# A change to a kernel

A Trainium2 kernel in raw Bass. Each change is traced through the code before it is run; then its result is given, and at the end why.

## The inputs

From the reference program:

~~~python
kernel_name = 'mk_gnn_ffn_d4_gnn_r32_24a8f5'
~~~

The reference program's inputs, by name, type and shape:

~~~text
x: float32 [3125, 256]
src: int32 [50000]
dst: int32 [50000]
edge_attr_64: float32 [50000, 64]
L0_gnn_W_fc: float32 [256, 256]
L0_gnn_W_e: float32 [64, 256]
L0_gnn_attn_h: float32 [8, 32]
L0_gnn_attn_e: float32 [8, 32]
L0_gnn_attn_t: float32 [8, 32]
L0_gnn_bias: float32 [8, 32]
L0_ffn_Wr: float32 [256, 8]
L0_ffn_br: float32 [8]
L0_ffn_W1: float32 [8, 256, 256]
L0_ffn_b1: float32 [8, 256]
L0_ffn_g1: float32 [8, 256]
L0_ffn_be1: float32 [8, 256]
L0_ffn_m1: float32 [8, 256]
L0_ffn_v1: float32 [8, 256]
L0_ffn_W2: float32 [8, 256, 256]
L0_ffn_b2: float32 [8, 256]
L0_ffn_g2: float32 [8, 256]
L0_ffn_be2: float32 [8, 256]
L0_ffn_m2: float32 [8, 256]
L0_ffn_v2: float32 [8, 256]
L0_ffn_Wo: float32 [8, 256, 256]
L0_ffn_bo: float32 [8, 256]
L1_gnn_Wq: float32 [256, 256]
L1_gnn_bq: float32 [256]
L1_gnn_Wk: float32 [256, 256]
L1_gnn_bk: float32 [256]
L1_gnn_Wv: float32 [256, 256]
L1_gnn_bv: float32 [256]
L1_gnn_Ws: float32 [256, 256]
L1_gnn_bs: float32 [256]
L1_gnn_Wl: float32 [3, 256, 256]
L1_gnn_bl: float32 [3, 256]
L1_gnn_Wr: float32 [3, 256, 256]
L1_gnn_gamma: float32 [3, 256]
L1_gnn_beta: float32 [3, 256]
L1_gnn_alpha_res: float32 []
L1_ffn_Wg: float32 [256, 8]
L1_ffn_bg: float32 [8]
L1_ffn_bias: float32 [8]
L1_ffn_W1: float32 [8, 256, 512]
L1_ffn_b1: float32 [8, 512]
L1_ffn_W2: float32 [8, 512, 256]
L1_ffn_b2: float32 [8, 256]
L2_gnn_W: float32 [256, 256]
L2_gnn_att_src: float32 [4, 64]
L2_gnn_att_dst: float32 [4, 64]
L2_gnn_bias: float32 [256]
L2_ffn_router_w: float32 [8, 256]
L2_ffn_w1: float32 [8, 256, 256]
L2_ffn_b1: float32 [8, 256]
L2_ffn_w2: float32 [8, 256, 256]
L2_ffn_b2: float32 [8, 256]
L3_gnn_W_in: float32 [256, 256]
L3_gnn_b_in: float32 [256]
L3_gnn_W_u0: float32 [320, 256]
L3_gnn_b_u0: float32 [256]
L3_gnn_W_u1: float32 [320, 256]
L3_gnn_b_u1: float32 [256]
L3_gnn_W_ro: float32 [256, 256]
L3_gnn_b_ro: float32 [256]
L3_ffn_W_fx: float32 [256, 512]
L3_ffn_b_fx: float32 [512]
L3_ffn_W_x: float32 [256, 512]
L3_ffn_b_x: float32 [512]
L3_ffn_W_slice: float32 [64, 64]
L3_ffn_b_slice: float32 [64]
L3_ffn_W_q: float32 [64, 64]
L3_ffn_W_k: float32 [64, 64]
L3_ffn_W_v: float32 [64, 64]
L3_ffn_W_out: float32 [512, 256]
L3_ffn_b_out: float32 [256]
L3_ffn_temperature: float32 [1, 8, 1, 1]
~~~

## The kernel

This version passes the check below. Parts that the changes do not touch are left out, as marked.

~~~python
from contextlib import ExitStack
import numpy as np
import concourse.bass as bass
from concourse import mybir
ALU = mybir.AluOpType
ACT = mybir.ActivationFunctionType
F32 = mybir.dt.float32
BF16 = mybir.dt.bfloat16
I32 = mybir.dt.int32
U32 = mybir.dt.uint32
AX_X = mybir.AxisListType.X
ds = bass.ds
P = 128
N = 3125
NT = -(-N // P)
NP_ = NT * P
E = 50000
D = 256
KD = D // P
EA = 64
STEPS = 416
GROUPS = 4
SPG = STEPS // GROUPS
SLOTS = STEPS * P
ROWS = -(-E // P) + 1
# ... lines 26 to 28 left out
NE = 8
CH = 5
TOK = CH * P
assert STEPS >= ROWS - 1 + NT - 1 and NT % CH == 0
# ... lines 33 to 40 stand in the diff
        self.eng, self.sem, self.at = eng, sem, start
    def then(self, ins):
        ins.then_inc(self.sem, 1)
        self.at = self.at + 1
        return ins
    def wait(self):
        self.eng.wait_ge(self.sem, self.at)
    def link(self, ins):
        self.then(ins)
        self.wait()
# ... lines 51 to 55 left out
    def sem(self, name):
        s = self.nc.alloc_semaphore(name + "_" + str(self.nc.next_id()))
        self.sems.append(s)
        return s
    def sb(self, name, shape, dt):
        return self.ctx.enter_context(self.nc.sbuf_tensor(name + "_" + str(self.nc.next_id()), shape, dt))
    def ps(self, name, shape, dt=F32):
        return self.ctx.enter_context(self.nc.psum_tensor(name + "_" + str(self.nc.next_id()), shape, dt))
# ... lines 64 to 70 left out
def edge_steps(nc, g):
    with Phase(nc) as ph:
        sb, ps, sem = ph.sb, ph.ps, ph.sem
# ... lines 74 to 77 left out
        ones = sb("ones", [P, P], F32)
# ... lines 79 to 82 left out
        rows = sb("rows", [P, 2, NT], F32)
        span = sb("span", [P, NT], F32)
        nst = sb("nst", [P, NT], F32)
        cum = sb("cum", [P, NT], F32)
        first = sb("first", [P, NT], F32)
        base = sb("base", [P, NT + 1], F32)
# ... lines 89 to 97 left out
        zero_rows = sb("zero_rows", [P, D], F32)
        cnt_ps = ps("cnt_ps", [P, NT + 1])
        loaded, consts, counted, summed, done, own, stored, gown = (
            sem(x) for x in ("loaded", "consts", "counted", "summed", "done", "own", "stored", "gown"))
        with nc.Block() as block:
            @block.sync
            def _(sp):
                sp.dma_start(dst_i[:], g.ins["dst_grid"]).then_inc(loaded, 16)
                sp.wait_ge(done, 1)
                with nc.allow_non_contiguous_dma("step tables of 4-byte elements"):
                    sp.dma_start(g.row_dram.rearrange("(g p) -> p g", g=GROUPS), g.row_b[:]).then_inc(stored, 16)
                    sp.dma_start(g.tile_dram.rearrange("(g p) -> p g", g=GROUPS), tile_i[:]).then_inc(stored, 16)
                sp.wait_ge(stored, 32)
                sp.dma_start(g.row_row[:], g.row_dram.rearrange("(a n) -> a n", a=1)).then_inc(stored, 16)
# ... lines 112 to 118 stand in the diff
                o.then(nc.gpsimd.memset(ones[:], 1.0))
                o.then(nc.gpsimd.memset(g.ident[:], 0.0))
                o.then(nc.gpsimd.memset(g.identb[:], 0.0))
# ... lines 122 to 131 left out
            def _(dve):
                o = Order(dve, own)
                v = nc.vector
                dve.wait_ge(loaded, 16)
# ... lines 136 to 166 left out
            def _(pe):
                pe.wait_ge(counted, 1)
                nc.tensor.matmul(cnt_ps[:], ones[0:ER, :], cnt[:], start=True, stop=True).then_inc(summed, 1)
def slot_tables(nc, g):
    with Phase(nc) as ph:
        sb, ps, sem = ph.sb, ph.ps, ph.sem
# ... lines 173 to 180 left out
        cut = sb("cut", [SPG, GROUPS, P], BF16)
# ... lines 182 to 184 left out
        turned = ps("turned", [P, 2, 512])
        loaded, own, tabbed, turn, taken, sent, sames, fr, loc_out = (sem(x) for x in (
            "loaded", "own", "tabbed", "turn", "taken", "sent", "sames", "fr", "loc_out"))
# ... lines 188 to 190 left out
            def _(pool):
                for q in range(GROUPS):
                    nc.gpsimd.indirect_dma_start(
                        out=ids_i[:, q, :, :].rearrange("p c l -> p (c l)"), out_offset=None, in_=g.ins["ids"],
                        in_offset=bass.IndirectOffsetOnAxis(ap=g.row_b[:, q:q + 1], axis=0)).then_inc(loaded, 16)
# ... lines 196 to 261 left out
def by_partition(ap):
    return ap.rearrange("(k p) c -> p k c", p=P)
# ... lines 264 to 270 left out
def node_rows(nc, g, srcs, w_drams, cols, bias, sinks, ln=False, xn=None, xt=None, relu_add=None):
    S = len(srcs)
# ... lines 273 to 277 left out
        sb, ps, sem = ph.sb, ph.ps, ph.sem
        w = sb("w", [P, S, KD, max(cols, 8)], F32)
        brow = sb("brow", [P, max(cols, 8)], F32)
        rows = sb("rows", [P, 2 * CH, D], F32) if ln and xn is None else None
# ... lines 282 to 287 left out
        ps_t = ps("ps_t", [P, 4, 512])
        ps_o = ps("ps_o", [P, 4, 512])
        w_in, own, rows_set, var_set, std_set, turned, taken, multiplied, summed, evacuated, stored = (sem(x) for x in (
            "w_in", "own", "rows_set", "var_set", "std_set", "turned", "taken", "multiplied", "summed", "evacuated", "stored"))
        loads = 16 * (len(w_drams) + (1 if bias is not None else 0))
# ... lines 293 to 423 left out
def loaded(nc, engine, row, at, n, top):
    _, values = nc.values_load_multi_w_load_instructions(
        row[0:1, ds(at, n)], engines=(engine,), min_val=0, max_val=top,
        skip_runtime_bounds_check_because="the step tables are clamped to this range where they are made")
    return values
class Ring:
    def __init__(self, nc, ph, g, name, width):
        self.nc, self.g = nc, g
        self.rows = ph.sb(f"{name}_rows", [P, W, width], F32)
        self.got = [ph.sem(f"{name}_got{b}") for b in range(Q)]
    def program(self, pool, table, used, at, kept=None):
        for n in range(STEPS // Q):
            if n >= Q:
                pool.wait_ge(used, at(n - Q))
                if kept is not None:
                    pool.wait_ge(kept[n % Q], 16 * (n // Q))
            for j in range(Q):
                self.nc.gpsimd.indirect_dma_start(
                    out=self.rows[:, (n % Q) * Q + j, :], out_offset=None, in_=table,
                    in_offset=bass.IndirectOffsetOnAxis(ap=self.g.src_a[:, n * Q + j:n * Q + j + 1], axis=0)
                ).then_inc(self.got[n % Q], 16)
def edge_sum(nc, g, table, acc, extra, heads=0):
    X = extra.shape[2] if extra is not None else 0
    C = D + X
    with Phase(nc) as ph:
        sb, ps, sem = ph.sb, ph.ps, ph.sem
# ... lines 450 to 465 stand in the diff
                    b = n % Q
                    if n >= Q:
                        sp.wait_ge(msg_set, n - Q + 1)
                    sp.dma_start(ring.rows[:, b * Q:(b + 1) * Q, :].rearrange("p j d -> p (j d)"), g.slot_rows[n]
                                 ).then_inc(ring.got[b], 16)
            @block.vector
            def _(dve):
                v = nc.vector
                v.memset(acc[:, :, 0:C], 0.0).then_inc(zeroed, 1)
                v.memset(odd[:], 0.0).then_inc(zeroed, 1)
                dve.wait_ge(zeroed, 2)
                dve.sem_inc(added, 8)
                def prepare(i, b):
# ... lines 479 to 491 stand in the diff
                        n = b * Q + j
                        dve.wait_ge(summed, i * W + n + 9)
                        dve.wait_ge(added, i * W + n + 7)
                        to = (odd if j % 2 else acc)[:, ds(tiles[j], 1), 0:C].rearrange("p a c -> p (a c)")
# ... lines 496 to 507 stand in the diff
                dve.wait_ge(added, STEPS + 8)
# ... lines 509 to 520 stand in the diff
                with nc.tensor.Fori(0, LOOPS) as i:
                    for b in range(Q):
                        pe.wait_ge(sel_set, i * Q + b + 1)
                        if X:
                            pe.wait_ge(extra_set, i * Q + b + 1)
                            pe.wait_ge(msg_set, i * Q + b + 1)
                        else:
                            pe.wait_ge(ring.got[b], i * share + share)
                        for j in range(Q):
                            n = b * Q + j
                            rhs = msg[:, b % 2, j, :] if X else ring.rows[:, n, :]
                            pe.wait_ge(added, i * W + n + 1)
                            nc.tensor.matmul(ps_a[:, n % 8, 0:C], sel[:, b % 2, j, :], rhs, start=True, stop=True).then_inc(summed, 1)
def edge_logits(nc, g, table, width, node_cols, logits, value0, key0, second=None, attr_w=None, dot_scale=None):
    C = node_cols.shape[2]
    H = logits.shape[2]
    with Phase(nc) as ph:
        sb, ps, sem = ph.sb, ph.ps, ph.sem
        ring = Ring(nc, ph, g, "logit", width)
# ... lines 540 to 548 left out
        sel_set, made, read, own = (sem(x) for x in ("sel_set", "made", "read", "own"))
# ... lines 550 to 555 left out
            def _(pool):
                ring.program(pool, table, read, lambda n: n + 3, kept)
# ... lines 558 to 571 left out
            def _(act):
                for n in range(STEPS // Q):
                    b = n % Q
                    act.wait_ge(ring.got[b], (n // Q) * 64 + 64)
                    act.dma_start(g.slot_rows[n].rearrange("p (j d) -> p j d", d=D),
                                  ring.rows[:, b * Q:(b + 1) * Q, value0:value0 + D]).then_inc(kept[b], 16)
                for b in range(Q):
                    act.wait_ge(kept[b], LOOPS * 16)
# ... lines 580 to 608 left out
                def body(i, more):
                    for b in range(Q):
                        if b + 1 < Q:
                            select(i, b + 1)
                        elif more:
                            select(i + 1, 0)
                        combine(i, b)
# ... lines 616 to 636 left out
def segment_max(nc, g, logits, maxima, H):
    C = {8: 16, 4: 32, 1: 104}[H]
    CH_, L = C * H, STEPS // C
    S = L * P
    B4 = -(-L // 4)
    with Phase(nc) as ph:
        sb, ps, sem = ph.sb, ph.ps, ph.sem
        lp = sb("lp", [P, L, C, H], F32)
        lt = sb("lt", [CH_, S], F32)
        cut = sb("cut", [CH_, S + 1], BF16)
# ... lines 647 to 650 left out
        over = sb("over", [1, 2, H, C], F32)
# ... lines 652 to 654 left out
        ps_c = ps("ps_c", [P, 512])
        ps_s = ps("ps_s", [P, 512])
        cut_in, own, laid, turned, kept, ended, lined, carried, begun, topped, back, taken = (sem(x) for x in (
            "cut_in", "own", "laid", "turned", "kept", "ended", "lined", "carried", "begun", "topped", "back", "taken"))
        with nc.Block() as block:
            @block.sync
            def _(sp):
                for c in range(C):
                    at = g.cut_slots[c * S:c * S + S + 1]
                    sp.dma_start(cut[c * H:(c + 1) * H, :], at.partition_broadcast(H)).then_inc(cut_in, 16)
                sp.wait_ge(cut_in, 16 * C)
# ... lines 666 to 734 left out
def bulk(nc, steps, loads=()):
    with Phase(nc) as ph:
        turn, loaded = ph.sem("turn"), ph.sem("loaded")
        with nc.Block() as block:
            @block.sync
            def _(sp):
                for out, in_ in loads:
                    sp.dma_start(out, in_).then_inc(loaded, 16)
                if loads:
                    sp.wait_ge(loaded, 16 * len(loads))
            @block.vector
            def _(dve):
                if loads:
                    dve.wait_ge(loaded, 16 * len(loads))
                for n, (who, make) in enumerate(steps):
                    if who == "v":
                        if n:
                            dve.wait_ge(turn, n)
                        make(nc.vector).then_inc(turn, 1)
            @block.scalar
            def _(act):
                if loads:
                    act.wait_ge(loaded, 16 * len(loads))
                for n, (who, make) in enumerate(steps):
                    if who == "a":
                        if n:
                            act.wait_ge(turn, n)
                        make(nc.scalar).then_inc(turn, 1)
def experts(nc, g, xt, hidden, w_last, b_last, wts):
    L = len(hidden)
    dims = [D] + [h[0].shape[2] for h in hidden] + [w_last.shape[2]]
    HF = TOK // 2
    order = []
# ... lines 768 to 773 left out
    at = {k: n for n, k in enumerate(inner)}
# ... lines 775 to 778 left out
        sb, ps, sem = ph.sb, ph.ps, ph.sem
        ws = [sb(f"w{l}", [P, NE, dims[l] // P, dims[l + 1]], F32) for l in range(L + 1)]
        hid = [sb(f"hid{l}", [P, 2, dims[l + 1] // P, TOK], F32) for l in range(L)]
        b_out = sb("b_out", [P, NE, D], F32)
        wc = sb("wc", [P, CH, NE], F32)
        part = sb("part", [P, CH, D], F32)
        shift = sb("shift", [P, CH, D], F32)
        y = sb("y", [P, CH, D], F32)
        ps_h = ps("ps_h", [P, 4, 512])
        ps_y = ps("ps_y", [P, 4, 512])
        w_in = [sem(f"w_in{e}") for e in range(NE)]
        b_in, made, shaped, made_y, added, stored, wc_in, own, shifted = (sem(x) for x in (
            "b_in", "made", "shaped", "made_y", "added", "stored", "wc_in", "own", "shifted"))
        with nc.Block() as block:
            @block.sync
            def _(sp):
                for e in range(NE):
                    for l in range(L + 1):
                        wd = hidden[l][0] if l < L else w_last
                        sp.dma_start(ws[l][:, e, :, :], by_partition(wd[e])).then_inc(w_in[e], 16)
                for e in range(NE):
                    sp.dma_start(b_out[:, e, :], b_last[e].partition_broadcast(P)).then_inc(b_in, 16)
                for e in range(NE):
                    sp.wait_ge(w_in[e], 16 * (L + 1))
# ... lines 803 to 894 left out
            def _(sp):
                for to, of in pairs:
                    sp.dma_start(to, of).then_inc(out, 16)
                sp.wait_ge(out, 16 * len(pairs))
# ... lines 899 to 902 left out
        sb = ph.sb
# ... lines 904 to 926 left out
        edge_sum(nc, g, None, acc, logits, heads=8)
        bias = sb("bias", [P, D], F32)
# ... lines 929 to 939 left out
    bc = lambda a: a.unsqueeze(2).broadcast_to([P, NT, NE])
# ... lines 941 to 946 left out
def ffn0(nc, g):
    with Phase(nc) as ph:
        sb = ph.sb
        xt = sb("xt", [P, KD, NP_], F32)
        w = sb("w", [P, NT, NE], F32)
        top, tot = sb("top", [P, NT], F32), sb("tot", [P, NT], F32)
        vec = [sb(f"vec{q}", [P, 5, NE, KD], F32) for q in range(2)]
        node_rows(nc, g, [g.x], [(g.ins["L0_ffn_Wr"], 0, 0)], NE, g.ins["L0_ffn_br"], [(0, NE, w, None)], ln=True, xt=xt)
        steps = softmax8(w[:], top[:], tot[:])
# ... lines 956 to 962 left out
                      ("v", lambda v, b=b, ga=ga: v.tensor_mul(b, b, ga)),
                      ("v", lambda v, b=b, be=be: v.tensor_add(b, b, be))]
        bulk(nc, steps, loads=[(vec[q][:], (g.ins["L0_ffn_vec1"], g.ins["L0_ffn_vec2"])[q]) for q in range(2)])
# ... lines 966 to 978 stand in the diff
        steps = [("v", lambda v: v.tensor_copy(iota[:], g.lane[:, 0:NE]))]
        for r in rows:
            steps.append(("v", lambda v, r=r: v.tensor_tensor(w[:], w[:], across(r[:]), ALU.add)))
        def largest(of, top, hot):
            return [("v", lambda v: v.tensor_reduce(top[:], of, AX_X, ALU.max)),
                    ("v", lambda v: v.tensor_tensor(eq[:], of, bc(top[:]), ALU.is_lt)),
                    ("v", lambda v: v.tensor_scalar(eq[:], eq[:], 100.0, None, ALU.mult)),
                    ("v", lambda v: v.tensor_tensor(eq[:], eq[:], across(iota[:]), ALU.add)),
                    ("v", lambda v: v.tensor_reduce(idx[:], eq[:], AX_X, ALU.min)),
                    ("v", lambda v: v.tensor_tensor(hot[:], across(iota[:]), bc(idx[:]), ALU.is_equal))]
# ... lines 989 to 1004 stand in the diff
        h = sb("h", [P, NT, D], F32)
        acc = sb("acc", [P, NT, AC], F32)
        extra = sb("extra", [P, STEPS, 2], F32)
        with Phase(nc) as p2:
# ... lines 1009 to 1011 left out
            with Phase(nc) as p3:
                k = p3.sb("k", [P, NT, D], F32)
                v_ = acc[:, :, 0:D]
                node_rows(nc, g, [g.x], [(g.ins["L1_gnn_Wq"], 0, 0), (g.ins["L1_gnn_Wk"], 0, D), (g.ins["L1_gnn_Wv"], 0, 2 * D), (g.ins["L1_gnn_Ws"], 0, 3 * D)],
                          4 * D, g.ins["L1_gnn_b"], [(0, D, q, None), (D, 2 * D, k, g.tab_kv[:, 0:D]), (2 * D, 3 * D, v_, g.tab_kv[:, D:2 * D]), (3 * D, 4 * D, h, None)],
                          ln=True)
# ... lines 1018 to 1022 left out
        edge_sum(nc, g, None, acc, extra, heads=1)
# ... lines 1024 to 1029 left out
        rows = lambda a: a.unsqueeze(1).broadcast_to([P, NT, D])
        bulk(nc, [("v", lambda v: v.tensor_scalar(den, den, 1e-20, None, ALU.max)),
# ... lines 1032 to 1040 left out
             loads=[(al[:, 0:1], row_bc(g.ins["L1_gnn_alpha_res"])), (gam[:].rearrange("p l d -> p (l d)"), row_bc(g.ins["L1_gnn_gamma"])),
# ... lines 1042 to 1049 left out
                      ("v", lambda v: v.tensor_scalar(h[:], h[:], al[:, 1:2], None, ALU.mult)),
                      ("v", lambda v: v.scalar_tensor_tensor(h[:], z[:], al[:, 0:1], h[:], ALU.mult, ALU.add)),
                      ("v", lambda v: v.tensor_scalar(h[:], h[:], 0.0, None, ALU.max))])
        bulk(nc, [("v", lambda v: v.tensor_add(g.x[:], g.x[:], h[:]))])
# ... lines 1054 to 1066 stand in the diff
        hw = sb("hw", [P, NT, D], F32)
        cols = sb("cols", [P, NT, 8], F32)
        a_s = sb("a_s", [P, NT, 4], F32)
        extra = sb("extra", [P, STEPS, 9], F32)
        adst, loop = cols[:, :, 0:4], cols[:, :, 4:8]
        with Phase(nc) as p2:
# ... lines 1073 to 1075 left out
            bulk(nc, head_dots(hw[:], ats[:], tmp[:], a_s[:], 4) + head_dots(hw[:], atd[:], tmp[:], adst, 4) + [
                ("v", lambda v: v.tensor_add(loop, a_s[:], adst)),
                ("v", lambda v: v.scalar_tensor_tensor(loop, loop, 0.2, loop, ALU.mult, ALU.max))],
                loads=[(ats[:], row_bc(g.ins["L2_gnn_att_src"])), (atd[:], row_bc(g.ins["L2_gnn_att_dst"]))])
# ... lines 1080 to 1093 left out
        edge_sum(nc, g, None, acc, extra, heads=4)
        bias = sb("bias", [P, D], F32)
        none = sb("none", [P, NT, 1], F32)
        feat, den, shf, has = acc[:, :, 0:D], acc[:, :, D:D + 4], acc[:, :, D + 4:D + 8], acc[:, :, D + 8:D + 9]
        own = lambda a: a.rearrange("p t (h d) -> p t h d", h=4)
        wide = lambda a: a.unsqueeze(3).broadcast_to([P, NT, 4, 64])
        end = sb("end", [P, NT, 1], F32)
        bulk(nc, [("v", lambda v: v.tensor_scalar(none[:], has, 0.5, None, ALU.is_lt)),
# ... lines 1102 to 1112 left out
                  ("v", lambda v: v.tensor_tensor(own(feat), own(feat), wide(den), ALU.mult)),
                  ("v", lambda v: v.tensor_add(g.x[:], g.x[:], feat)),
                  ("v", lambda v: v.tensor_tensor(g.x[:], g.x[:], bias[:].unsqueeze(1).broadcast_to([P, NT, D]), ALU.add))],
             loads=[(bias[:], row_bc(g.ins["L2_gnn_bias"]))])
# ... lines 1117 to 1130 stand in the diff
        ring = Ring(nc, ph, g, "max", D)
        w = sb("w", [EA, D], F32)
        att = sb("att", [EA, W, P], F32)
        same = sb("same", [P, Q, GP], BF16)
        msg = sb("msg", [P, W, D], F32)
        run = sb("run", [P, Q, KD, GP], F32)
        back = sb("back", [P, W, D], F32)
        ps_e = ps("ps_e", [P, 2, 512])
        ps_t = ps("ps_t", [P, 2, KD, 512])
# ... lines 1140 to 1142 left out
        stored = [sem(f"stored{b}") for b in range(Q)]
        w_in, zeroed, made, mixed, turned, ran, returned, taken = (sem(x) for x in (
            "w_in", "zeroed", "made", "mixed", "turned", "ran", "returned", "taken"))
        with nc.Block() as block:
            @block.gpsimd
            def _(pool):
                ring.program(pool, table, mixed, lambda n: 2 * n + 4)
            @block.sync
            def _(sp):
                sp.dma_start(w[:], w_dram).then_inc(w_in, 16)
# ... lines 1153 to 1177 left out
                def turn(i, b):
                    pe.wait_ge(ran, i * 8 + 2 * b + 6)
                    pe.wait_ge(mixed, i * 8 + 2 * b + 4)
                    for c in range(KD):
                        for j in range(Q):
                            ins = t.transpose(ps_t[:, b % 2, c, j * P:(j + 1) * P], msg[:, b * Q + j, c * P:(c + 1) * P], g.ident[:])
                        ins.then_inc(turned, 1)
# ... lines 1185 to 1266 left out
        sb, sem = ph.sb, ph.sem
        top = sb("top", [P, NT, D], F32)
        found = [sem(f"found{q}") for q in range(CH)]
        added = sem("added")
        with nc.Block() as block:
            @block.gpsimd
            def _(pool):
                for n in range(NT):
                    nc.gpsimd.indirect_dma_start(
                        out=top[:, n, :], out_offset=None, in_=g.seg_rows,
                        in_offset=bass.IndirectOffsetOnAxis(ap=g.seg_end[:, n:n + 1], axis=0)).then_inc(found[n // CH], 16)
            @block.vector
            def _(dve):
                for q in range(CH):
                    dve.wait_ge(found[q], CH * 16)
                    at = hv[:, q * CH:(q + 1) * CH, :]
                    nc.vector.tensor_tensor(at, at, top[:, q * CH:(q + 1) * CH, :], ALU.add).then_inc(added, 1)
def gnn3(nc, g):
    with Phase(nc) as ph:
        sb = ph.sb
# ... lines 1287 to 1293 left out
def ffn3(nc, g):
    H, G, C = 8, 64, 64
    M = H // 2
    HF = TOK // 2
    with Phase(nc) as ph:
        sb = ph.sb
# ... lines 1300 to 1310 left out
    sb = ph.sb
    xt = sb("xt", [P, KD, NP_], F32)
# ... lines 1313 to 1318 left out
    node_rows(nc, g, [g.x], [], 0, None, [], ln=True, xt=xt)
    with Phase(nc) as p2:
        made, zed = p2.sem("made"), p2.sem("zed")
        with nc.Block() as block:
            @block.gpsimd
            def _(pool):
                nc.gpsimd.memset(wsl[:], 0.0).then_inc(zed, 1)
                nc.gpsimd.memset(tok[:], 0.0).then_inc(zed, 1)
                nc.gpsimd.iota(real[:], [[P, NT]], 0, 1, allow_small_or_imprecise_dtypes=True).then_inc(made, 1)
# ... lines 1328 to 1336 left out
        sb, ps, sem = p2.sb, p2.ps, p2.sem
# ... lines 1338 to 1342 left out
        top, tot = sb("top", [P, 2, H], F32), sb("tot", [P, 2, H], F32)
# ... lines 1344 to 1347 left out
        ps_t = ps("ps_t", [P, 1, 512])
        ps_s = ps("ps_s", [P, 2, 512])
        ones, xc_in, mid, midded, lmade, lread, zset, eset, wset, fmade, fset, tmade, ttaken, smade, sread, own = (
            sem(x) for x in ("ones", "xc_in", "mid", "midded", "lmade", "lread", "zset", "eset", "wset", "fmade", "fset",
                             "tmade", "ttaken", "smade", "sread", "own"))
# ... lines 1353 to 1460 left out
    sb, ps, sem = ph.sb, ph.ps, ph.sem
# ... lines 1462 to 1468 left out
    at = sb("at", [G, H, G], F32)
    att = sb("att", [G, H, G], F32)
    top, tot = sb("top", [G, H], F32), sb("tot", [G, H], F32)
    ost = sb("ost", [C, H, P], F32)
    pss = [ps(f"ps{n}", [P, 512]) for n in range(8)]
    w_in, own, pe_own = sem("w_in"), sem("own"), sem("pe_own")
    flat = lambda a: a.rearrange("p h g -> p (h g)")
    with nc.Block() as block:
        @block.sync
        def _(sp):
            for t, s_ in ((wq[:], g.ins["L3_ffn_W_q"]), (wk[:], g.ins["L3_ffn_W_k"]), (wv[:], g.ins["L3_ffn_W_v"]),
                          (wout[:], g.ins["L3_ffn_W_out"].rearrange("(h c) d -> c h d", c=C))):
                sp.dma_start(t, s_).then_inc(w_in, 16)
            sp.wait_ge(w_in, 64)
# ... lines 1483 to 1519 left out
        def _(act):
            act.wait_ge(own, 12)
            nc.scalar.activation(at[:], at[:], ACT.Exp).then_inc(own, 1)
# ... lines 1523 to 1554 left out
def slices_out(nc, g, ph, wt, mix, M):
    sb, ps, sem = ph.sb, ph.ps, ph.sem
    wc = sb("wc", [P, M, TOK], F32)
    bias = sb("bias", [P, D], F32)
    ps_o = ps("ps_o", [P, 4, 512])
    b_in, laid, made, added, biased = (sem(x) for x in ("b_in", "laid", "made", "added", "biased"))
    with nc.Block() as block:
        @block.sync
        def _(sp):
            sp.dma_start(bias[:], row_bc(g.ins["L3_ffn_b_out"])).then_inc(b_in, 16)
            sp.wait_ge(b_in, 16)
        @block.scalar
        def _(act):
            with nc.scalar.Fori(0, NT // CH) as i:
                act.wait_ge(made, i * CH)
                nc.scalar.activation(wc[:], wt[:, :, ds(i * TOK, TOK)], ACT.Copy).then_inc(laid, 1)
        @block.tensor
        def _(pe):
            with nc.tensor.Fori(0, NT // CH) as i:
                pe.wait_ge(laid, i + 1)
                for t in range(CH):
                    pe.wait_ge(added, i * CH + max(t - 3, 0))
                    for m in range(M):
                        ins = nc.tensor.matmul(ps_o[:, t % 4, 0:D], wc[:, m, t * P:(t + 1) * P], mix[:, m, :],
                                               start=m == 0, stop=m == M - 1)
                    ins.then_inc(made, 1)
        @block.vector
        def _(dve):
# ... lines 1583 to 1586 left out
            with nc.vector.Fori(0, NT // CH) as i:
                for t in range(CH):
                    dve.wait_ge(made, i * CH + t + 1)
                    xs = g.x[:, ds(i * CH + t, 1), :].rearrange("p a d -> p (a d)")
                    v.tensor_tensor(xs, xs, ps_o[:, t % 4, 0:D], ALU.add).then_inc(added, 1)
STAGES = [gnn0, ffn0, gnn1, ffn1, gnn2, ffn2, gnn3, ffn3]
def build(nc, ins, out, first=0, last=8):
    g = Net()
    g.ins = ins
    def dram(name, shape, dt=F32):
        return nc.dram_tensor(name, shape, dt, kind="Internal").ap()
    with ExitStack() as ctx:
        def sb(name, shape, dt=F32):
            return ctx.enter_context(nc.sbuf_tensor(name, shape, dt))
# ... lines 1601 to 1605 left out
        g.cut_slots = dram("cut_slots", [SLOTS + 1], BF16)
        g.tab = dram("tab", [NP_, D])
        g.seg_rows = dram("seg_rows", [SLOTS + P, D])
        g.tab_kv = dram("tab_kv", [NP_, 2 * D])
# ... lines 1610 to 1615 stand in the diff
        g.slot1 = sb("slot1", [P, STEPS])
        g.pidx = sb("pidx", [P, 1])
        g.seg_end = sb("seg_end", [P, NT], I32)
        g.row_row = sb("row_row", [1, STEPS], I32)
# ... lines 1620 to 1624 left out
        g.loc_a = sb("loc_a", [P, STEPS])
# ... lines 1626 to 1633 left out
                def _(sp):
                    sp.dma_start(g.x[:], tile_rows(g.ins["x_in"])).then_inc(xin, 16)
                    sp.wait_ge(xin, 16)
# ... lines 1637 to 1674 left out
    ins = {k[3:]: nc.dram_tensor(k, a.shape, mybir.dt.from_np(a.dtype), kind="ExternalInput").ap()
           for k, a in arrays.items()}
# ... lines 1677 to 1680 left out
~~~

## The check

Each version is built for the chip and then run in the instruction-level simulator with its race detector on. The run must end, and the outputs must be finite and agree with the reference within bounds. A version can fail by a data race, a semaphore race, a deadlock, NaN or inf, wrong values, a read of memory that it has not written, or a refusal by the build. The simulator fills memory that was never written with NaN and refuses most reads of bytes that still belong to an earlier tile.

## Change 1, to the kernel above

~~~diff
--- before.py
+++ after.py
@@ -33,8 +33,10 @@
 AC = 272
 W = 16
 Q = 4
+ES = 57
 LOOPS = STEPS // W
 GP = Q * P
+assert ES >= (2 * NP_ + NE * (P - 1)) // P and ES % 3 == 0
 assert STEPS % W == 0 and W == 4 * Q
 class Order:
     def __init__(self, eng, sem, start=0):
@@ -112,7 +114,9 @@
                 sp.dma_start(g.tile_row[:], g.tile_dram.rearrange("(a n) -> a n", a=1)).then_inc(stored, 16)
                 sp.wait_ge(consts, 2)
                 sp.dma_start(g.seg_rows[SLOTS:SLOTS + P, :], zero_rows[:]).then_inc(stored, 16)
-                sp.wait_ge(stored, 80)
+                for n in range(ES):
+                    sp.dma_start(g.moe_x[n * P:(n + 1) * P, :], zero_rows[:]).then_inc(stored, 16)
+                sp.wait_ge(stored, 80 + 16 * ES)
             @block.gpsimd
             def _(pool):
                 o = Order(pool, gown)
@@ -450,16 +454,26 @@
         ring = Ring(nc, ph, g, "edge", D)
         odd = sb("odd", [P, NT, C], F32)
         sel = sb("sel", [P, 2, Q, P], F32)
+        far = sb("far", [P, 2, Q, P], F32) if X else None
         msg = sb("msg", [P, 2, Q, C], F32) if X else None
         ps_a = ps("ps_a", [P, 8, 512])
-        zeroed, sel_set, extra_set, msg_set, summed, added = (sem(x) for x in (
-            "zeroed", "sel_set", "extra_set", "msg_set", "summed", "added"))
+        zeroed, sel_set, extra_set, msg_set, summed, added, far_set = (sem(x) for x in (
+            "zeroed", "sel_set", "extra_set", "msg_set", "summed", "added", "far_set"))
         share = 16 if table is None else 64
         with nc.Block() as block:
             @block.gpsimd
             def _(pool):
                 if table is not None:
                     ring.program(pool, table, summed, lambda n: n * Q + Q + 8)
+                for n in range(STEPS // Q if table is None else 0):
+                    b = n % Q
+                    pool.wait_ge(ring.got[b], (n // Q) * share + share)
+                    pool.wait_ge(summed, n * Q + 4)
+                    nc.gpsimd.tensor_tensor(
+                        msg[:, b % 2, :, 0:D].rearrange("p j (h d) -> p j h d", h=heads),
+                        ring.rows[:, b * Q:(b + 1) * Q, :].rearrange("p j (h d) -> p j h d", h=heads),
+                        extra[:, n * Q:n * Q + Q, 0:heads].unsqueeze(3).broadcast_to([P, Q, heads, D // heads]),
+                        ALU.mult).then_inc(msg_set, 1)
             @block.sync
             def _(sp):
                 for n in range(STEPS // Q if table is None else 0):
@@ -479,13 +493,6 @@
                     at = ds(i * W + b * Q, Q)
                     v.tensor_tensor(sel[:, b % 2, :, :], g.lane[:].unsqueeze(1).broadcast_to([P, Q, P]),
                                     g.loc_a[:, at].unsqueeze(2).broadcast_to([P, Q, P]), ALU.is_equal).then_inc(sel_set, 1)
-                    if X:
-                        dve.wait_ge(ring.got[b], i * share + share)
-                        v.tensor_tensor(
-                            msg[:, b % 2, :, 0:D].rearrange("p j (h d) -> p j h d", h=heads),
-                            ring.rows[:, b * Q:(b + 1) * Q, :].rearrange("p j (h d) -> p j h d", h=heads),
-                            extra[:, at, 0:heads].unsqueeze(3).broadcast_to([P, Q, heads, D // heads]),
-                            ALU.mult).then_inc(msg_set, 1)
                 def add(i, b):
                     tiles = loaded(nc, mybir.EngineType.DVE, g.tile_row, i * W + b * Q, Q, NT - 1)
                     for j in range(Q):
@@ -496,12 +503,14 @@
                         v.tensor_tensor(to, to, ps_a[:, n % 8, 0:C], ALU.add).then_inc(added, 1)
                 def body(i, more):
                     for b in range(Q):
-                        if b + 1 < Q:
-                            prepare(i, b + 1)
-                        elif more:
-                            prepare(i + 1, 0)
+                        if not X:
+                            if b + 1 < Q:
+                                prepare(i, b + 1)
+                            elif more:
+                                prepare(i + 1, 0)
                         add(i, b)
-                prepare(0, 0)
+                if not X:
+                    prepare(0, 0)
                 with nc.vector.Fori(0, LOOPS - 1) as i:
                     body(i, True)
                 body(LOOPS - 1, False)
@@ -509,12 +518,22 @@
                 v.tensor_tensor(acc[:, :, 0:C], acc[:, :, 0:C], odd[:], ALU.add).then_inc(zeroed, 1)
             @block.scalar
             def _(act):
+                def measure(n):
+                    if n >= 2:
+                        act.wait_ge(sel_set, n - 1)
+                    for j in range(Q):
+                        ins = nc.scalar.activation(far[:, n % 2, j, :], g.lane[:], ACT.Abs, scale=-1.0,
+                                                   bias=g.loc_a[:, n * Q + j:n * Q + j + 1])
+                    ins.then_inc(far_set, 1)
                 if X:
-                    with nc.scalar.Fori(0, LOOPS) as i:
-                        for b in range(Q):
-                            act.wait_ge(summed, i * W + b * Q + 4)
-                            nc.scalar.activation(msg[:, b % 2, :, D:C], extra[:, ds(i * W + b * Q, Q), :],
-                                                 ACT.Copy).then_inc(extra_set, 1)
+                    measure(0)
+                    for n in range(STEPS // Q):
+                        if n + 1 < STEPS // Q:
+                            measure(n + 1)
+                        act.wait_ge(summed, n * Q + 4)
+                        nc.scalar.activation(msg[:, n % 2, :, D:C], extra[:, n * Q:n * Q + Q, :], ACT.Copy).then_inc(extra_set, 1)
+                        act.wait_ge(far_set, n + 1)
+                        nc.scalar.activation(sel[:, n % 2, :, :], far[:, n % 2, :, :], ACT.Relu, scale=-1.0, bias=1.0).then_inc(sel_set, 1)
             @block.tensor
             def _(pe):
                 pe.sem_inc(summed, 8)
@@ -966,13 +985,12 @@
         experts(nc, g, xt, [(g.ins["L0_ffn_W1"], ACT.Relu, vec[0][:, 1, :, :], vec[0][:, 0, :, :]),
                             (g.ins["L0_ffn_W2"], ACT.Relu, vec[1][:, 1, :, :], vec[1][:, 0, :, :])],
                 g.ins["L0_ffn_Wo"], g.ins["L0_ffn_bo"], w)
-def top2(nc, g, w, bias_rows=()):
+def top2(nc, g, w, oh, oh2, w0, w1, bias_rows=()):
     with Phase(nc) as ph:
         sb = ph.sb
         iota = sb("iota", [P, NE], F32)
-        eq, oh, rest = (sb(n, [P, NT, NE], F32) for n in ("eq", "oh", "rest"))
-        oh2 = sb("oh2", [P, NT, NE], F32)
-        m1, m2, idx, w0 = (sb(n, [P, NT], F32) for n in ("m1", "m2", "idx", "w0"))
+        eq, rest = (sb(n, [P, NT, NE], F32) for n in ("eq", "rest"))
+        m1, idx = (sb(n, [P, NT], F32) for n in ("m1", "idx"))
         rows = [sb(f"row{n}", [P, NE], F32) for n in range(len(bias_rows))]
         bc = lambda a: a.unsqueeze(2).broadcast_to([P, NT, NE])
         across = lambda a: a.unsqueeze(1).broadcast_to([P, NT, NE])
@@ -989,16 +1007,242 @@
         steps += largest(w[:], m1, oh)
         steps += [("v", lambda v: v.tensor_scalar(rest[:], oh[:], -BIG, None, ALU.mult)),
                   ("v", lambda v: v.tensor_tensor(rest[:], rest[:], w[:], ALU.add))]
-        steps += largest(rest[:], m2, oh2)
-        steps += [("v", lambda v: v.tensor_sub(m2[:], m2[:], m1[:])),
-                  ("a", lambda a: a.activation(m2[:], m2[:], ACT.Exp)),
-                  ("v", lambda v: v.tensor_scalar(w0[:], m2[:], 1.0, None, ALU.add)),
+        steps += largest(rest[:], w1, oh2)
+        steps += [("v", lambda v: v.tensor_sub(w1[:], w1[:], m1[:])),
+                  ("a", lambda a: a.activation(w1[:], w1[:], ACT.Exp)),
+                  ("v", lambda v: v.tensor_scalar(w0[:], w1[:], 1.0, None, ALU.add)),
                   ("v", lambda v: v.reciprocal(w0[:], w0[:])),
-                  ("v", lambda v: v.tensor_mul(m2[:], m2[:], w0[:])),
-                  ("v", lambda v: v.tensor_tensor(oh[:], oh[:], bc(w0[:]), ALU.mult)),
-                  ("v", lambda v: v.tensor_tensor(oh2[:], oh2[:], bc(m2[:]), ALU.mult)),
-                  ("v", lambda v: v.tensor_add(w[:], oh[:], oh2[:]))]
+                  ("v", lambda v: v.tensor_mul(w1[:], w1[:], w0[:]))]
         bulk(nc, steps, loads=[(r[:], row_bc(d)) for r, d in zip(rows, bias_rows)])
+def assign_slots(nc, g, oh, oh2, slot, eid):
+    with Phase(nc) as ph:
+        sb, ps, sem = ph.sb, ph.ps, ph.sem
+        before, ones = sb("before", [P, P], F32), sb("ones", [P, P], F32)
+        picked = sb("picked", [P, NT, NE], F32)
+        keep, tot, cum = (sb(n, [P, NE, NT], F32) for n in ("keep", "tot", "cum"))
+        many_i = sb("many_i", [P, NE], I32)
+        many, end, base = (sb(n, [P, NE], F32) for n in ("many", "end", "base"))
+        place, part = (sb(n, [P, NT, NE], F32) for n in ("place", "part"))
+        slot_f = sb("slot_f", [P, 2, NT], F32)
+        past = sb("past", [1, ES + 3, NE], F32)
+        eid_f = sb("eid_f", [1, ES + 3], F32)
+        ps_r, ps_c = ps("ps_r", [P, 512]), ps("ps_c", [P, 512])
+        own, chosen, counted = sem("own"), sem("chosen"), sem("counted")
+        flat = lambda a: a.rearrange("p a b -> p (a b)")
+        with nc.Block() as block:
+            @block.vector
+            def _(dve):
+                v = nc.vector
+                o = Order(dve, own)
+                o.then(v.tensor_scalar(before[:], g.lane[:], g.pidx[:], None, ALU.is_gt))
+                o.then(v.memset(ones[:], 1.0))
+                o.link(v.tensor_add(picked[:], oh[:], oh2[:]))
+                dve.sem_inc(chosen, 1)
+                o.link(v.memset(keep[:], 1.0))
+                o.link(v.memset(keep[:, :, 0:1], 0.0))
+                dve.wait_ge(counted, 1)
+                o.link(v.tensor_copy(tot[:], ps_c[:, 0:NT * NE].rearrange("p (t e) -> p e t", e=NE)))
+                o.link(v.tensor_tensor_scan(flat(cum[:]), flat(keep[:]), flat(tot[:]), 0.0, ALU.mult, ALU.add))
+                o.then(v.tensor_sub(tot[:], cum[:], tot[:]))
+                o.link(v.tensor_scalar(many_i[:], cum[:, :, NT - 1], float(P - 1), None, ALU.add))
+                o.link(v.tensor_scalar(many_i[:], many_i[:], 7, None, ALU.arith_shift_right))
+                o.link(v.tensor_copy(many[:], many_i[:]))
+                o.link(v.tensor_tensor_scan(end[:], ones[:, 0:NE], many[:], 0.0, ALU.mult, ALU.add))
+                o.then(v.tensor_sub(base[:], end[:], many[:]))
+                o.link(v.tensor_tensor(past[:], end[0:1, :].unsqueeze(1).broadcast_to([1, ES + 3, NE]),
+                                       g.lane[0:1, 0:ES + 3].unsqueeze(2).broadcast_to([1, ES + 3, NE]), ALU.is_le))
+                o.then(v.tensor_reduce(eid_f[:], past[:], AX_X, ALU.add))
+                o.link(v.scalar_tensor_tensor(cum[:], base[:].unsqueeze(2).broadcast_to([P, NE, NT]), float(P), tot[:], ALU.mult, ALU.add))
+                o.then(v.tensor_scalar(eid[:], eid_f[:], float(NE - 1), None, ALU.min))
+                o.link(v.tensor_tensor(place[:], ps_r[:, 0:NT * NE].rearrange("p (t e) -> p t e", e=NE),
+                                       cum[:].rearrange("p e t -> p t e"), ALU.add))
+                for c, hot in enumerate((oh, oh2)):
+                    o.link(v.tensor_tensor(part[:], place[:], hot[:], ALU.mult))
+                    o.link(v.tensor_reduce(slot_f[:, c, :], part[:], AX_X, ALU.add))
+                o.then(v.tensor_copy(slot[:], slot_f[:]))
+            @block.tensor
+            def _(pe):
+                pe.wait_ge(chosen, 1)
+                nc.tensor.matmul(ps_c[:, 0:NT * NE], ones[:], picked[:].rearrange("p t e -> p (t e)"), start=True, stop=True)
+                nc.tensor.matmul(ps_r[:, 0:NT * NE], before[:], picked[:].rearrange("p t e -> p (t e)"), start=True, stop=True
+                                 ).then_inc(counted, 1)
+def routed_experts(nc, g, xn, w_first, func, b1, w_last, b_last, slot, eid, w0, w1, skip=False):
+    F = w_first.shape[2]
+    M = F // P
+    R = 3
+    with Phase(nc) as ph:
+        sb, ps, sem = ph.sb, ph.ps, ph.sem
+        wf = sb("wf", [P, R, KD, F], F32)
+        wl = sb("wl", [P, NE, M, D], F32)
+        b_out = sb("b_out", [P, NE, D], F32)
+        xs = sb("xs", [P, R, D], F32)
+        xs_t = sb("xs_t", [P, R, KD, P], F32)
+        hid = sb("hid", [P, R, M, P], F32)
+        y = sb("y", [P, R, D], F32)
+        back = sb("back", [P, CH, 2, D], F32)
+        ps_t = ps("ps_t", [P, R, 512])
+        ps_h = ps("ps_h", [P, R, 512])
+        ps_y = ps("ps_y", [P, 2, 512])
+        xs_in = [sem(f"xs_in{b}") for b in range(R)]
+        wf_in = [sem(f"wf_in{b}") for b in range(R)]
+        out = [sem(f"out{b}") for b in range(R)]
+        found = [sem(f"found{b}") for b in range(CH)]
+        w_in, placed, turned, taken, made, shaped, made_y, added, mixed = (sem(x) for x in (
+            "w_in", "placed", "turned", "taken", "made", "shaped", "made_y", "added", "mixed"))
+        LOADS = 16 * (2 * NE + 1)
+        def at(i, j):
+            return (i, j) if j < R else (i + 1, j - R)
+        with nc.Block() as block:
+            @block.gpsimd
+            def _(pool):
+                for c in range(2):
+                    for t in range(NT):
+                        nc.gpsimd.indirect_dma_start(
+                            out=g.moe_x, out_offset=bass.IndirectOffsetOnAxis(ap=slot[:, c, t:t + 1], axis=0),
+                            in_=xn[:, t, :], in_offset=None).then_inc(placed, 16)
+                for b in range(R):
+                    pool.wait_ge(out[b], 16 * (ES // R))
+                for t in range(NT):
+                    if t >= CH:
+                        pool.wait_ge(mixed, 2 * (t - CH) + 2)
+                    for c in range(2):
+                        nc.gpsimd.indirect_dma_start(
+                            out=back[:, t % CH, c, :], out_offset=None, in_=g.moe_y,
+                            in_offset=bass.IndirectOffsetOnAxis(ap=slot[:, c, t:t + 1], axis=0)).then_inc(found[t % CH], 16)
+            @block.sync
+            def _(sp):
+                for e in range(NE):
+                    sp.dma_start(wl[:, e, :, :], by_partition(w_last[e])).then_inc(w_in, 16)
+                for e in range(NE):
+                    sp.dma_start(b_out[:, e, :], b_last[e].partition_broadcast(P)).then_inc(w_in, 16)
+                sp.dma_start(b1[0], b1[1]).then_inc(w_in, 16)
+                sp.wait_ge(w_in, LOADS)
+                sp.wait_ge(placed, 16 * 2 * NT)
+                def load(i, j):
+                    sp.dma_start(xs[:, j, :], g.moe_x[ds((i * R + j) * P, P), :]).then_inc(xs_in[j], 16)
+                def load_first(j, e):
+                    sp.dma_start(wf[:, j, :, :], w_first[ds(e, 1), :, :].rearrange("a (k p) c -> p (a k) c", p=P)).then_inc(wf_in[j], 16)
+                es = loaded(nc, mybir.EngineType.SP, eid, 0, R, NE - 1)
+                for j in range(R):
+                    load(0, j)
+                    load_first(j, es[j])
+                with nc.sync.Fori(0, ES // R - 1) as i:
+                    es = loaded(nc, mybir.EngineType.SP, eid, i * R + R, R, NE - 1)
+                    for j in range(R):
+                        sp.wait_ge(turned, i * R + j + 1)
+                        load(i + 1, j)
+                        sp.wait_ge(made, i * R + j + 1 + R)
+                        load_first(j, es[j])
+                        sp.wait_ge(added, i * R + j + 1 + R)
+                        sp.dma_start(g.moe_y[ds((i * R + j) * P, P), :], y[:, j, :]).then_inc(out[j], 16)
+                for j in range(R):
+                    n = ES - R + j
+                    sp.wait_ge(added, n + 1 + R)
+                    sp.dma_start(g.moe_y[n * P:(n + 1) * P, :], y[:, j, :]).then_inc(out[j], 16)
+                for b in range(R):
+                    sp.wait_ge(out[b], 16 * (ES // R))
+            @block.tensor
+            def _(pe):
+                pe.sem_inc(made, R)
+                pe.sem_inc(made_y, R)
+                def turn(i, j):
+                    i, j = at(i, j)
+                    pe.wait_ge(xs_in[j], i * 16 + 16)
+                    pe.wait_ge(taken, i * R + j + 1)
+                    for k in range(KD):
+                        ins = nc.tensor.transpose(ps_t[:, j, k * P:(k + 1) * P], xs[:, j, k * P:(k + 1) * P], g.ident[:])
+                    ins.then_inc(turned, 1)
+                def first(i, j):
+                    i, j = at(i, j)
+                    pe.wait_ge(wf_in[j], i * 16 + 16)
+                    pe.wait_ge(taken, i * R + j + 1 + R)
+                    pe.wait_ge(shaped, i * R + j + 1)
+                    for m in range(M):
+                        for k in range(KD):
+                            ins = nc.tensor.matmul(ps_h[:, j, m * P:(m + 1) * P],
+                                                   wf[:, j, k, m * P:(m + 1) * P],
+                                                   xs_t[:, j, k, :], start=k == 0, stop=k == KD - 1)
+                    ins.then_inc(made, 1)
+                def last(i, j, e):
+                    pe.wait_ge(shaped, i * R + j + 1 + R)
+                    pe.wait_ge(added, i * R + j + 1 + (2, 0, 1)[j])
+                    for m in range(M):
+                        ins = nc.tensor.matmul(ps_y[:, j % 2, 0:D], hid[:, j, m, :],
+                                               wl[:, ds(e, 1), m, :].rearrange("p a c -> p (a c)"), start=m == 0, stop=m == M - 1)
+                    ins.then_inc(made_y, 1)
+                def body(i, more):
+                    es = loaded(nc, mybir.EngineType.PE, eid, i * R, R, NE - 1)
+                    for j in range(R):
+                        if more or j + 2 < R:
+                            turn(i, j + 2)
+                        if more or j + 1 < R:
+                            first(i, j + 1)
+                        last(i, j, es[j])
+                pe.wait_ge(w_in, LOADS)
+                turn(0, 0)
+                turn(0, 1)
+                first(0, 0)
+                with nc.tensor.Fori(0, ES // R - 1) as i:
+                    body(i, True)
+                body(ES // R - 1, False)
+            @block.scalar
+            def _(act):
+                a = nc.scalar
+                act.sem_inc(taken, R)
+                act.sem_inc(shaped, R)
+                def take(i, j):
+                    i, j = at(i, j)
+                    act.wait_ge(turned, i * R + j + 1)
+                    act.wait_ge(made, i * R + j + 1)
+                    a.activation(xs_t[:, j, :, :].rearrange("p k n -> p (k n)"), ps_t[:, j, 0:D], ACT.Copy).then_inc(taken, 1)
+                def shape(i, j, e):
+                    i, j = at(i, j)
+                    act.wait_ge(made, i * R + j + 1 + R)
+                    act.wait_ge(made_y, i * R + j + 1)
+                    for m in range(M):
+                        ins = a.activation(hid[:, j, m, :], ps_h[:, j, m * P:(m + 1) * P], func,
+                                           bias=b1[0][:, ds(e, 1), m:m + 1].rearrange("p a c -> p (a c)"))
+                    ins.then_inc(shaped, 1)
+                def body(i, more):
+                    es = loaded(nc, mybir.EngineType.Activation, eid, i * R, R + 1, NE - 1)
+                    for j in range(R):
+                        if more or j + 2 < R:
+                            take(i, j + 2)
+                        if more or j + 1 < R:
+                            shape(i, j + 1, es[j + 1])
+                act.wait_ge(w_in, LOADS)
+                take(0, 0)
+                take(0, 1)
+                shape(0, 0, loaded(nc, mybir.EngineType.Activation, eid, 0, 1, NE - 1)[0])
+                with nc.scalar.Fori(0, ES // R - 1) as i:
+                    body(i, True)
+                body(ES // R - 1, False)
+            @block.vector
+            def _(dve):
+                v = nc.vector
+                dve.sem_inc(added, R)
+                if skip:
+                    dve.wait_ge(placed, 16 * 2 * NT)
+                    v.tensor_add(g.x[:], g.x[:], xn[:]).then_inc(mixed, 1)
+                    dve.wait_ge(mixed, 1)
+                    dve.sem_inc(mixed, 1)
+                else:
+                    dve.sem_inc(mixed, 2)
+                dve.wait_ge(w_in, LOADS)
+                with nc.vector.Fori(0, ES // R) as i:
+                    es = loaded(nc, mybir.EngineType.DVE, eid, i * R, R, NE - 1)
+                    for j in range(R):
+                        dve.wait_ge(made_y, i * R + j + 1 + R)
+                        dve.wait_ge(out[j], i * 16)
+                        v.tensor_tensor(y[:, j, :], ps_y[:, j % 2, 0:D], b_out[:, ds(es[j], 1), :].rearrange("p a c -> p (a c)"),
+                                        ALU.add).then_inc(added, 1)
+                for t in range(NT):
+                    dve.wait_ge(found[t % CH], 32 * (t // CH) + 32)
+                    for c, by in enumerate((w0, w1)):
+                        if c:
+                            dve.wait_ge(mixed, 2 * t + 3)
+                        v.scalar_tensor_tensor(g.x[:, t, :], back[:, t % CH, c, :], by[:, t:t + 1], g.x[:, t, :], ALU.mult, ALU.add
+                                               ).then_inc(mixed, 1)
 def gnn1(nc, g):
     with Phase(nc) as ph:
         sb = ph.sb
@@ -1054,13 +1298,16 @@
 def ffn1(nc, g):
     with Phase(nc) as ph:
         sb = ph.sb
-        xt = sb("xt", [P, KD, NP_], F32)
-        w = sb("w", [P, NT, NE], F32)
         b1 = sb("b1", [P, NE, 4], F32)
-        node_rows(nc, g, [g.x], [(g.ins["L1_ffn_Wg"], 0, 0)], NE, None, [(0, NE, w, None)], ln=True, xt=xt)
-        top2(nc, g, w, (g.ins["L1_ffn_bg"], g.ins["L1_ffn_bias"]))
-        bulk(nc, [("v", lambda v: v.tensor_copy(b1[:], b1[:]))], loads=[(b1[:], g.ins["L1_ffn_b1"])])
-        experts(nc, g, xt, [(g.ins["L1_ffn_W1"], ACT.Relu, None, b1)], g.ins["L1_ffn_W2"], g.ins["L1_ffn_b2"], w)
+        xn = sb("xn", [P, NT, D], F32)
+        w, oh, oh2 = (sb(n, [P, NT, NE], F32) for n in ("w", "oh", "oh2"))
+        w0, w1 = sb("w0", [P, NT], F32), sb("w1", [P, NT], F32)
+        slot, eid = sb("slot", [P, 2, NT], I32), sb("eid", [1, ES + 3], I32)
+        node_rows(nc, g, [g.x], [(g.ins["L1_ffn_Wg"], 0, 0)], NE, None, [(0, NE, w, None)], ln=True, xn=xn)
+        top2(nc, g, w, oh, oh2, w0, w1, (g.ins["L1_ffn_bg"], g.ins["L1_ffn_bias"]))
+        assign_slots(nc, g, oh, oh2, slot, eid)
+        routed_experts(nc, g, xn, g.ins["L1_ffn_W1"], ACT.Relu, (b1[:], g.ins["L1_ffn_b1"]), g.ins["L1_ffn_W2"], g.ins["L1_ffn_b2"],
+                       slot, eid, w0, w1)
 def gnn2(nc, g):
     with Phase(nc) as ph:
         sb = ph.sb
@@ -1117,14 +1364,16 @@
 def ffn2(nc, g):
     with Phase(nc) as ph:
         sb = ph.sb
-        xt = sb("xt", [P, KD, NP_], F32)
-        w = sb("w", [P, NT, NE], F32)
         b1 = sb("b1", [P, NE, KD], F32)
         xn = sb("xn", [P, NT, D], F32)
-        node_rows(nc, g, [g.x], [(g.ins["L2_ffn_router_w"], 0, 0)], NE, None, [(0, NE, w, None)], ln=True, xt=xt, xn=xn)
-        top2(nc, g, w)
-        bulk(nc, [("v", lambda v: v.tensor_add(g.x[:], g.x[:], xn[:]))], loads=[(b1[:], g.ins["L2_ffn_b1"])])
-        experts(nc, g, xt, [(g.ins["L2_ffn_w1"], ACT.Gelu, None, b1)], g.ins["L2_ffn_w2"], g.ins["L2_ffn_b2"], w)
+        w, oh, oh2 = (sb(n, [P, NT, NE], F32) for n in ("w", "oh", "oh2"))
+        w0, w1 = sb("w0", [P, NT], F32), sb("w1", [P, NT], F32)
+        slot, eid = sb("slot", [P, 2, NT], I32), sb("eid", [1, ES + 3], I32)
+        node_rows(nc, g, [g.x], [(g.ins["L2_ffn_router_w"], 0, 0)], NE, None, [(0, NE, w, None)], ln=True, xn=xn)
+        top2(nc, g, w, oh, oh2, w0, w1)
+        assign_slots(nc, g, oh, oh2, slot, eid)
+        routed_experts(nc, g, xn, g.ins["L2_ffn_w1"], ACT.Gelu, (b1[:], g.ins["L2_ffn_b1"]), g.ins["L2_ffn_w2"], g.ins["L2_ffn_b2"],
+                       slot, eid, w0, w1, skip=True)
 def edge_max(nc, g, table, w_dram, hv):
     with Phase(nc) as ph:
         sb, ps, sem = ph.sb, ph.ps, ph.sem
@@ -1610,6 +1859,8 @@
         g.tab8 = dram("tab8", [NP_, D + 8])
         g.tab4 = dram("tab4", [NP_, D + 4])
         g.slot_rows = dram("slot_rows", [STEPS // Q, P, Q * D])
+        g.moe_x = dram("moe_x", [ES * P, D])
+        g.moe_y = dram("moe_y", [ES * P, D])
         g.ident = sb("ident", [P, P])
         g.identb = sb("identb", [P, P], BF16)
         g.lane = sb("lane", [P, P])
~~~

### Trace

1. The diff, hunk by hunk.
   - Constants: `ES = 57` and an assert.
   - `edge_steps`: 57 DMAs of `zero_rows` to `g.moe_x`; final wait `80 + 16 * ES`.
   - `edge_sum`: new `far` and `far_set`. The product into `msg[..., 0:D]` moves from Vector to Pool. For `X`, `sel` is made on Scalar as relu(1 - |loc - lane|).
   - `top2`: outputs `oh, oh2, w0, w1`.
   - `assign_slots`: new; banks `ps_r`, `ps_c`; semaphores `own, chosen, counted`.
   - `routed_experts`: new; `wf, xs, xs_t, hid, y` with 3 slots, `back` with 5, PSUM 3+3+2 banks, and many semaphores.
   - `ffn1`, `ffn2`: call the new functions.
   - DRAM `moe_x`, `moe_y`.

2. Constants. NT = 25 and NP_ = 3200, so (6400 + 8*127)//128 = 7416//128 = 57. 57 % 3 = 0, giving 19 trips of R = 3. The assert holds and 57 blocks bound the sum of the rounded-up expert counts. Every `moe_x` row is first zeroed, and the zero DMAs follow `sp.wait_ge(consts, 2)`, the wait already placed before another read of `zero_rows`. The total is 80 + 912 = 992, as counted.

3. `edge_sum`: are `msg` and `sel` overwritten under the matmuls? `pe.sem_inc(summed, 8)` is the base. Step n reuses the buffer of n-2, whose matmuls end at 8 + 4(n-1) = 4n + 4. Both Pool and Scalar use `wait_ge(summed, n * Q + 4)`. At n = 0 and 1 the base meets 4 and 8; at n = 50 it takes 204, the end of step 49's predecessor 48 (8 + 196). Closed.

4. `ring.rows`: SP refills after `msg_set >= n - Q + 1`, which is Pool's product n-4. `got[b]` receives one DMA per trip and the next is issued only after that product, so its counts cannot mix. `far`: `measure(n)` overwrites slot n%2 after `sel_set >= n - 1`, the Relu of n-2. The Relu waits `far_set >= n + 1`; Scalar is strict FIFO, so the increment on the fourth Abs covers the other three. The matmul waits on `sel_set`, `extra_set` and `msg_set`, one increment each per step. Pool touches only SBUF here. Integers give relu(1-0) = 1 and otherwise 0. Closed.

5. Space. `far` adds 2*4*128*4 = 4096 bytes. In `gnn2`, the visible tensors (x 25600, hw 25600, acc up to 27200, odd 26500, extra 14976, ring 16384, msg 8480, sel and far 8192) are about 153 KB, far from 208 KiB. `routed_experts` with F = 512 takes 12288 + 32768 + 8192 + 3072 + 3072 + 6144 + 3072 + 10240 = 78848 bytes. PSUM: 8 banks exactly.

6. `top2` and `assign_slots`. `before[p, j] = j > p`, so `ps_r` holds the count of earlier partitions and `ps_c` the total per tile. `picked` is waited on through `own` before `dve.sem_inc(chosen, 1)`. `counted` sits on the second matmul, and matmuls complete in order, so both banks are ready. `keep` has 0 at t = 0, so the scan restarts per expert. Each dependent pair is separated by an `o.link`, whose wait counts all earlier `then`s; `eid_f` precedes the linked `cum`, and `base` precedes the linked `past`. Slots are base*128 + exclusive tile total + rank: unique, below 57*128. `eid` has 60 entries, clamped to 7; the Scalar read reaches 54 + 3 = 57. Closed.

7. The block pipeline, tile n = 3i + j. Bases: `made, made_y, taken, shaped, added` all 3.
   - `turn(n)` needs taken >= n+1, that is take n-3: `ps_t` is free.
   - `first(n)` needs taken >= n+4 and shaped >= n+1: `xs_t` is filled and `ps_h` is free.
   - `take(n)` needs made >= n+1, that is first n-3: `xs_t` is free.
   - `shape(n)` needs made_y >= n+1: `hid` is free.
   - `ps_y` uses j % 2, so tiles 0,1,2,3 use banks 0,1,0,0. Tile 3 needs the add of tile 2: 3 + 3 = 6, and the wait is n + 1 + 2 = 6. Tile 4 needs add 1: 5, wait 5. Tile 5 needs add 3: 7, wait 5 + 1 + 1 = 7. Right in all three.

8. Does the pipeline stop? PE at tile n turns n+2; SP issued that load at step n-1 before its `made` wait. Scalar takes n+2 after first n-1, already issued. SP's store of n follows `added`, and Vector's `out[j] >= i * 16` asks only for the store of n-3. No cycle. SP reloads `xs` after `turned`, `wf` after `made >= n + 4`, that is first n. Accumulation groups in a `ps_h` bank run one after another, so clearing bits at a new start does no harm.

9. The combine loop. Pool gathers into `back[:, t % CH, c, :]` after `pool.wait_ge(mixed, 2 * (t - CH) + 2)` for t >= 5. Does that cover Vector's reads of tile t-5? Vector starts with `dve.sem_inc(mixed, 2)`; with `skip` the add gives 1 and `sem_inc` another 1, again 2. Each tile adds 2. After tile t-5, `mixed` = 2 + 2(t-5) + 2 = 2(t-5) + 4. Pool waits only for 2(t-5) + 2.

10. First trips: t = 5 waits for 2, which is the starting value, so the wait holds before any read of `back[:, 0]`. t = 6 waits for 4, meaning tile 0 done, yet it overwrites slot 1, tile 1's. At t = 24 it waits for 40, tile 18 done, while slot 4 belongs to tile 19. The base of 2 is confirmed by Vector's own `dve.wait_ge(mixed, 2 * t + 3)`: at t = 0 it asks for 3, the base plus the c = 0 update. The bound is short by one tile throughout.

11. Does another wait order it? Pool's earlier waits are on `out[b]`, which precede all mixing, so they say nothing about `back`. `found` goes from Pool to Vector, not back. Thus the gather of t = 5 into slot 0 and the `scalar_tensor_tensor` reads of t = 0 are ordered by nothing.

12. A second consequence: `found[0]` can hold increments of t = 0 and t = 5 together, and Vector's wait for 32 can be met by a mix. The Trainium skill's DMA page says that two DMAs sharing one semaphore can fill a count before the first has fully landed. In likely timing, ten gathers precede t = 5's, so the unordered write meets the earlier read before its completion increment arrives.

13. Remaining places. `placed` is waited at its full 800 before `moe_x` loads; all `moe_y` stores are complete before the gathers. With slots unique, the scatters do not overlap. In the mixing itself, c = 1 waits for c = 0, so `g.x` is safe.

14. Ranking. The missing ordering on `back` is present on every schedule, first in `ffn1`. It reads as a data race in SBUF, with a semaphore race on `found` from the same short wait as the nearest alternative. The earlier phases close, so the forecast is a data race reported between Pool's gather and Vector's read of `back`.

Verdict before the run: it fails with a data race (chance of passing: 5 in 100).

### Result

The version failed with a data race.

~~~text
RaceCondition: Single-core race (core 0)
WRITE(back_21146) without proper synchronization with prior op WRITE(back_21146) that updates found0_21159 to 16, but this WRITE only waited on found0_21159 >= 0 since its last clear or decrement (4697 increments before that are not counted). Both are SDMA packets (numbered per (queue, engine) ring, over the whole run, in the order their producers registered them): prior is packets on SWDGE queue 0 (qPoolDynamic) engines 0,1,2,3,4,5,6,7,8,9,10,11,12,13,14,15 (#2134 on engine 0); current is packets on SWDGE queue 0 (qPoolDynamic) engines 0,1,2,3,4,5,6,7,8,9,10,11,12,13,14,15 (#2144 on engine 0) [cut]
Prior Instruction I-21331 :  PL DMACopy out=[dt.float32@back_21146_set:[[2560, 128], [1, 256]]] in=[dt.float32@moe_y_set:[[256, 7296], [1, 256]], dt.int32@slot_20451_set:[[50, 128], [1, 1]], R[Pool_last_index_21329]] queue=qPoolDynamic mode=Copy oob_is_err=True cce_op=AluOpType.bypass single_packet=False ant_dge_precooked=False  update:S[found0_21159]+=16
Current Instruction I-21362 :  PL DMACopy out=[dt.float32@back_21146_set:[[2560, 128], [1, 256]]] in=[dt.float32@moe_y_set:[[256, 7296], [1, 256]], dt.int32@slot_20451_set+5:[[50, 128], [1, 1]], R[Pool_last_index_21360]] queue=qPoolDynamic mode=Copy oob_is_err=True cce_op=AluOpType.bypass single_packet=False ant_dge_precooked=False  update:S[found0_21159]+=16
~~~

## Trying a fix

Steps 9 and 10 found this short wait. The message shows it write against write: `slot` without offset is tile 0's gather, `slot+5` tile 5's, both into `back` slot 0. No wait connects the second to `found0` reaching 16. Both quoted instructions and counts are whole; packet text is cut.

~~~diff
--- before.py
+++ after.py
@@ -1105,5 +1105,5 @@
                 for t in range(NT):
                     if t >= CH:
-                        pool.wait_ge(mixed, 2 * (t - CH) + 2)
+                        pool.wait_ge(mixed, 2 * (t - CH) + 4)
                     for c in range(2):
                         nc.gpsimd.indirect_dma_start(
~~~

With the base of 2, tile t-5's second update brings `mixed` to 2(t-5) + 4. Vector waited for 32 on the slot's `found` before it, so both old gathers have landed and been read before the slot is refilled. Tile 5 needs only tile 0, whose gathers are already issued, so no deadlock arises. No space changes. The `skip` base is also 2. The rest of `ffn1`, `gnn2` and `ffn2` have yet to run, the main risk. Chance of passing: 88 in 100.

The patched version passed the check.

The pass confirms that the patched wait orders each refill of `back` after its slot's last read, in the simulator only; no chip run was made. It cures the fault; for the `c = 0` gather it waits one update longer than that gather's own rows need. One phrase in the forecast needs correcting: "waited for 32" fits only tiles 0 to 4, since the wait is `32 * (t // CH) + 32`.

## Why change 1 failed

The rule that decides is on the Trainium skill's DMA page: placing two DMAs on the same engine or queue does not order the later one's write after the earlier one's write; a wait on the earlier one's completion does. The change itself adds this `back` and its guard, in `routed_experts`. A chip would be exposed too, since a later gather may replace rows that Vector has not read; no chip run was made.

The trace in hindsight. The trace's verdict, a data race, was right. Steps 9 and 10 decided it, and their counts hold on a recount.

Step 14 is false in "reported between Pool's gather and Vector's read of `back`": the message names two Pool gathers, a write against a write. The end of step 12 expects the same pair as step 14. The unordered read in step 11 is real but was not the pair reported. Step 12's mixing on `found` is real, and the repair removes it.

The pass of the patched version supports, in the simulator only, steps 3, 4, 7 and 8. Step 2 rested on a left-out write of `zero_rows`. Step 5's total for `gnn2` is partial.

To carry over. When a semaphore that frees ring slots is given a starting value, recount every waiter with that base: the wait for reusing a slot must be at least the base plus all increments up to and including that of the slot's last read. Placing both gathers on one DMA queue does not replace that wait.
